# Splitting the probability-transpose blocks, their SBUF moves and the query column order into two-tile groups

A Trainium2 kernel in raw Bass, reviewed for correctness before it was run.

## The reference

~~~python
import numpy as np
import jax
import jax.numpy as jnp
def _softmax(x, axis=-1):
    return jax.nn.softmax(x, axis=axis)
def _gelu(x):
    return jax.nn.gelu(x, approximate=True)
def _silu(x):
    return jax.nn.silu(x)
def _sigmoid(x):
    return jax.nn.sigmoid(x)
def _layernorm(x, axis=-1, eps=1e-05):
    m = jnp.mean(x, axis=axis, keepdims=True)
    v = jnp.var(x, axis=axis, keepdims=True)
    return (x - m) / jnp.sqrt(v + eps)
def _scatter_add(tgt, idx, src, axis=0):
    return tgt.at[idx].add(src)
def _segment_sum(src, seg, n):
    return jax.ops.segment_sum(src, seg, n)
kernel_name = 'mk_xattn_seq_d1_seqx_r2_d3dc25'
def setup_inputs(seed: int=0):
    np.random.seed(seed)
    _w = jnp.asarray
    def _rec_inputs():
        import jax
        import jax.numpy as jnp
        _rk = jax.random.key(seed)
        x = -0.0003929 + 0.9999 * jax.random.normal(jax.random.fold_in(_rk, 1), (8, 512, 1024), jnp.float32)
        _lenS = 512 - jax.random.randint(jax.random.fold_in(_rk, 7), (8,), 0, max(1, 512 // 4) + 1, jnp.int32)
        _lenS2 = 512 - jax.random.randint(jax.random.fold_in(_rk, 8), (8,), 0, max(1, 512 // 4) + 1, jnp.int32)
        _ctx_2048P = jax.random.normal(jax.random.fold_in(_rk, 11), (8, 16, 1024), jnp.float32)
        _ctx_2048c = jax.random.dirichlet(jax.random.fold_in(_rk, 511), 0.3 * jnp.ones((16,), jnp.float32), (8, 512))
        _ctx_2048t = jnp.einsum('bsk,bkd->bsd', _ctx_2048c, _ctx_2048P)
        _ctx_2048t = _ctx_2048t * jax.lax.rsqrt(jnp.mean(jnp.square(_ctx_2048t)) + 1e-12) * 0.953939
        ctx_2048 = 2.81802e-05 + 1.00001 * (_ctx_2048t + 0.3 * jax.random.normal(jax.random.fold_in(_rk, 611), (8, 512, 1024), jnp.float32))
        return (x, ctx_2048)
    x, ctx_2048 = _rec_inputs()
    def _L0_xattn_setup():
        import jax, jax.numpy as jnp
        import numpy as np
        B, C1, C2, N = (8, 512, 512, 1024)
        D = C2 // 8
        key = jax.random.key(seed)
        ks = jax.random.split(key, 8)
        s1 = 1.0 / np.sqrt(C1)
        s2 = 1.0 / np.sqrt(C2)
        return {'x1': jax.random.normal(ks[0], (B, C1, N), jnp.float32), 'x2': jax.random.normal(ks[1], (B, C2, N), jnp.float32), 'Wq': jax.random.uniform(ks[2], (D, C1), jnp.float32, -s1, s1), 'bq': jax.random.uniform(ks[3], (D,), jnp.float32, -s1, s1), 'Wk': jax.random.uniform(ks[4], (D, C2), jnp.float32, -s2, s2), 'bk': jax.random.uniform(ks[5], (D,), jnp.float32, -s2, s2), 'Wv': jax.random.uniform(ks[6], (C1, C2), jnp.float32, -s2, s2), 'bv': jax.random.uniform(ks[7], (C1,), jnp.float32, -s2, s2)}
    _L0_xattn_all = _L0_xattn_setup()
    _L0_xattn_in = {k: v for k, v in _L0_xattn_all.items() if k in ('Wq', 'bq', 'Wk', 'bk', 'Wv', 'bv')}
    del _L0_xattn_all
    return {'x': x, 'ctx_2048': ctx_2048, 'L0_xattn_Wq': _L0_xattn_in['Wq'], 'L0_xattn_bq': _L0_xattn_in['bq'], 'L0_xattn_Wk': _L0_xattn_in['Wk'], 'L0_xattn_bk': _L0_xattn_in['bk'], 'L0_xattn_Wv': _L0_xattn_in['Wv'], 'L0_xattn_bv': _L0_xattn_in['bv']}
def reference(x, ctx_2048, L0_xattn_Wq, L0_xattn_bq, L0_xattn_Wk, L0_xattn_bk, L0_xattn_Wv, L0_xattn_bv):
    import jax
    import jax.numpy as jnp
    def _L0_xattn_ref(x1, x2, Wq, bq, Wk, bk, Wv, bv):
        import jax, jax.numpy as jnp
        import numpy as np
        B, C1, C2, N = (8, 512, 512, 1024)
        D = C2 // 8
        q = jnp.einsum('bcn,dc->bnd', x1, Wq) + bq
        k = jnp.einsum('bcn,dc->bdn', x2, Wk) + bk[:, None]
        v = jnp.einsum('bcn,dc->bdn', x2, Wv) + bv[:, None]
        attn = jax.nn.softmax(jnp.einsum('bnd,bdm->bnm', q, k), axis=2)
        attn_out = jnp.einsum('bcm,bnm->bcn', v, attn)
        return attn_out + x1
    x = _L0_xattn_ref(x, ctx_2048, L0_xattn_Wq, L0_xattn_bq, L0_xattn_Wk, L0_xattn_bk, L0_xattn_Wv, L0_xattn_bv)
    return x
_drawn_inputs = setup_inputs
def setup_inputs(seed=0):
    import zlib
    import numpy as np
    out = dict(_drawn_inputs(seed))
    spreads = {}
    factors = {'L0_xattn_bq': 2.746, 'L0_xattn_bk': 8.0}
    for name, (base, spread) in spreads.items():
        noise = np.random.default_rng([zlib.crc32(name.encode()), seed]).standard_normal(out[name].shape)
        drawn = base * np.exp(spread * noise) if base else spread * noise
        out[name] = jnp.asarray(drawn.astype(out[name].dtype))
    for name, factor in factors.items():
        out[name] = (out[name] * factor).astype(out[name].dtype)
    return out
~~~

## The kernel before

This version passed the check below.

Parts that the change does not touch are left out, as marked.

~~~python
from contextlib import ExitStack
import concourse.bass as bass
from concourse import mybir
F32 = mybir.dt.float32
F32R = mybir.dt.float32r
ACT = mybir.ActivationFunctionType
ALU = mybir.AluOpType
AX_X = mybir.AxisListType.X
B, C, N, D = 8, 512, 1024, 64
P = 128
KT = C // P
CT = C // P
MT = N // P
HALVES = 2
NH = N // HALVES
NT = NH // P
ST = HALVES * NT
OG = HALVES * CT
ACC = MT + OG
BANKS = 4
OUTS = 4
WARM = 4
WARM_COLS = 256
Q = 32
NQ = P // Q
PAIRS = MT // 2
DVE_PAIRS = PAIRS // 2 + PAIRS
MOVED = NQ * NQ * 16
V_BANK0 = (0, 1, 2, 3, 0, 1, 0, 1)
Q_BANK = 3
OUT_BANK = (2, 3, 0, 1)
V_BANK = (2, 3, 0, 1, 2, 3, 0, 1)
ROW_PARTS = 11
ROW_PART = {"out00": 1, "out02": 2, "q": 3, "out10": 4, "k_low": 5, "k_high": 6, "out12": 7,
            "v0": 8, "v2": 9, "v4": 10, "v6": 11}
LAST_MS = 2
VW = C - D
L_MOVES = 2 * NQ * 16
QH = NH // 2
HEAD = KT * P * N
TAIL = KT * P * NH
WKQ = P * C
def build(nc, x1_d, x2_d, bq_d, bk_d, bv_d, front_d, out_d):
    head_d = front_d[0:HEAD].rearrange("(k p n) -> k p n", k=KT, p=P)
    wkq_d = front_d[HEAD:HEAD + WKQ].rearrange("(p n) -> p n", p=P)
    tail_d = front_d[HEAD + WKQ:HEAD + WKQ + TAIL].rearrange("(j p n) -> j p n", j=KT // 2, p=P)
    with ExitStack() as ctx:
        def sb(name, shape, dt):
            return ctx.enter_context(nc.sbuf_tensor(name, shape, dt))
        def psum(name, shape):
            return ctx.enter_context(nc.psum_tensor(name, shape, F32))
        def sem(name):
            return ctx.enter_context(nc.semaphore(name))
        stage1 = sb("stage1", [P, KT, N], F32)
        stage2 = sb("stage2", [P, KT, N], F32)
        xs_hi = sb("xs_hi", [P, KT, N], F32R)
        xs_lo = sb("xs_lo", [P, KT, N], F32R)
        vt_hi = sb("vt_hi", [P, MT, C], F32R)
        vt_lo = sb("vt_lo", [P, MT, C], F32R)
        probs = sb("probs", [P, 2, N], F32)
        blocks = sb("blocks", [P, NQ, MT, NT, Q], F32)
        pt_raw = sb("pt_raw", [P, NQ, MT, P], F32)
        pt_hi = sb("pt_hi", [P, MT, NH], F32R)
        pt_lo = sb("pt_lo", [P, MT, NH], F32R)
        q_st = sb("q_st", [P, N], F32R)
        q_dup = sb("q_dup", [P, N], F32R)
        v_sum = sb("v_sum", [P, C], F32)
        k_hh = sb("k_hh", [P, N], F32R)
        k_ll = sb("k_ll", [P, N], F32R)
        sums = sb("sums", [P, N], F32)
        full = sums[0:D, :]
        cross = sums[D:2 * D, :]
        o_sb = sb("o_sb", [P, OUTS, NH], F32)
        wv_hi = sb("wv_hi", [P, KT, C], F32R)
        wv_lo = sb("wv_lo", [P, KT, C], F32R)
        wq_s = sb("wq_s", [P, KT, P], F32R)
        wk_s = sb("wk_s", [P, KT, 3 * D], F32R)
        ident = sb("ident", [P, P], F32)
        bias_q = sb("bias_q", [D, 1], F32)
        bias_k = sb("bias_k", [D, 1], F32)
        bias_v = sb("bias_v", [P, CT], F32)
        negmax = sb("negmax", [P, ST], F32)
        rowsum = sb("rowsum", [P, ST], F32)
        inv = sb("inv", [P, ST], F32)
        v_part = sb("v_part", [P, 2, MT, Q], F32)
        pt_rows = pt_raw[:].rearrange("p i m r -> p m i r")
        raw = pt_raw[:].rearrange("p i m r -> p (i m r)")
        heads = raw.rearrange("p (k n) -> p k n", k=KT)
        head_raw = heads[:, :, 0:NH]
        wv_raw = heads[:, :, NH:N]
        tail_raw = stage2[:, 0:KT // 2, :].rearrange("p j (i n) -> p (j i) n", i=2)
        wk_raw = v_sum[:, 0:KT * D].rearrange("p (k d) -> p k d", d=D)
        wq_raw = v_sum[:, KT * D:2 * KT * D].rearrange("p (k d) -> p k d", d=D)
        probs0 = blocks[:].rearrange("p j m t r -> p (j m t r)").rearrange("p (t n) -> p t n", t=NT)
        probs1 = raw.rearrange("p (t n) -> p t n", t=NT)
        x0_hi = pt_hi[:].rearrange("p (k a) n -> p k (a n)", k=KT)
        x0_lo = pt_lo[:].rearrange("p (k a) n -> p k (a n)", k=KT)
        part_blocks = cross.rearrange("p (j m r) -> p j m r", j=NQ, m=MT)
        wk_both = wk_s[:, :, 0:2 * D]
        wk_v = wk_s[:, :, D:3 * D]
        acc_ps = psum("acc_ps", [P, BANKS, NH])
        s_ps = psum("s_ps", [P, 2, 2, NH])
        s_wkq = sem("s_wkq")
        s_bk = sem("s_bk")
        s_bqv = sem("s_bqv")
        s_in1 = [sem(f"s_in1_{k}") for k in range(KT)]
        s_in2 = [sem(f"s_in2_{k}") for k in range(KT)]
        s_res = [sem(f"s_res_{i}") for i in range(OUTS)]
        s_out = [sem(f"s_out_{i}") for i in range(OUTS)]
        s_moved = sem("s_moved")
        s_zero = sem("s_zero")
        s_head = [sem(f"s_head_{k}") for k in range(KT)]
        s_tail = [sem(f"s_tail_{j}") for j in range(KT // 2)]
        s_headhi0 = sem("s_headhi0")
        s_headhi = sem("s_headhi")
        s_headlo = sem("s_headlo")
        s_xhi_a = sem("s_xhi_a")
        s_xlo_a = sem("s_xlo_a")
        s_ka = sem("s_ka")
        s_kcross_a = sem("s_kcross_a")
        s_ksum_a = sem("s_ksum_a")
        s_kcopy = sem("s_kcopy")
        s_qa = sem("s_qa")
        s_qcross_a = sem("s_qcross_a")
        s_qsum_a = sem("s_qsum_a")
# ... lines 126 to 145 left out
        s_ksum = sem("s_ksum")
        s_qhi = sem("s_qhi")
        s_qlo = sem("s_qlo")
        s_qdup_hi = sem("s_qdup_hi")
        s_qdup_lo = sem("s_qdup_lo")
# ... lines 151 to 156 left out
        s_norm = sem("s_norm")
        s_blk = sem("s_blk")
        s_phi = sem("s_phi")
        s_plo = sem("s_plo")
# ... lines 161 to 172 left out
        s_kpre = sem("s_kpre")
        s_khalf = sem("s_khalf")
        s_part = sem("s_part")
        s_part_moved = sem("s_part_moved")
        s_vlo = sem("s_vlo")
        block = ctx.enter_context(nc.Block())
        def first_probs(t):
            return probs0[:, t, :] if t < NT else probs1[:, t - NT, :]
        def t_banks(t):
            return acc_ps[:, 2:4, :] if t < 2 else s_ps[:, t % 2, :, :]
        def turned(t):
            return t_banks(t).rearrange("p a (m r) -> p (a m) r", r=Q)
        def pt_tile(pt, t):
            return pt.rearrange("p m (i t r) -> p t (m i) r", i=NQ, t=NT)[:, t, :, :]
        def turned_blocks(i):
            return blocks[:, :, :, i, :].rearrange("p j m r -> p m j r")
        def pair(pt, j):
            return pt[:, 2 * j:2 * j + 2, :].rearrange("p m (i r) -> p m i r", r=P)
        def by_rows(x, h):
            return x[:, h * NH:(h + 1) * NH].rearrange("p (i t r) -> p t i r", i=NQ, t=NT)
        def tiles(x, h):
            return x[:, h * NH:(h + 1) * NH].rearrange("p (t i r) -> p t i r", i=NQ, t=NT)
        def half_of(b, h):
            return b * HALVES + h
        @block.sync
        def _(sp):
            def load_x1(b, k):
                sp.dma_start(stage1[:, k, :], x1_d[b, k * P:(k + 1) * P, :]).then_inc(s_in1[k], 16)
            def load_x2(b, k):
                sp.dma_start(stage2[:, k, :], x2_d[b, k * P:(k + 1) * P, :]).then_inc(s_in2[k], 16)
            def residual(b, h, c):
                sp.dma_start(o_sb[:, c, :],
                             x1_d[b, c * P:(c + 1) * P, h * NH:(h + 1) * NH]).then_inc(s_res[c], 16)
            def next_residual(b, h, c):
                sp.wait_ge(s_out[c], half_of(b, h) * 16)
                residual(b, h, c)
            def store(b, h, c):
                sp.wait_ge(s_acc, b * ACC + BANKS + MT + h * CT + c + 1)
                sp.dma_start(out_d[b, c * P:(c + 1) * P, h * NH:(h + 1) * NH],
                             o_sb[:, c, :]).then_inc(s_out[c], 16)
            def store_halves(b, c):
                for i in range(2):
                    sp.wait_ge(s_end, i + 1)
                    sp.dma_start(out_d[b, c * P:(c + 1) * P, NH + i * QH:NH + (i + 1) * QH],
                                 o_sb[:, c, i * QH:(i + 1) * QH]).then_inc(s_out[c], 16)
            def move(b, h):
                sp.wait_ge(s_blk, half_of(b, h) * NT + NT)
                for step in range(NQ):
                    for i in range(NQ):
                        j = (i + step) % NQ
                        sp.dma_start(pt_raw[j * Q:(j + 1) * Q, i, :, :],
                                     blocks[i * Q:(i + 1) * Q, j, :, :, :].rearrange("p m t r -> p m (t r)")
                                     ).then_inc(s_moved, 16)
            def move_part(b, first):
                sp.wait_ge(s_part, b)
                if not first:
                    sp.wait_ge(s_vlo, b * MT - MT)
                for i in range(2):
                    for j in range(NQ):
                        sp.dma_start(v_part[j * Q:(j + 1) * Q, i, :, :],
                                     part_blocks[i * Q:(i + 1) * Q, j, :, :]).then_inc(s_part_moved, 16)
            def next_x1(b, k):
                sp.wait_ge((s_x1lo_e, s_x1lo_o)[k % 2], b * 2 - 2 + k // 2 + 1)
                load_x1(b, k)
            def next_x2(b, k):
                sp.wait_ge((s_x2lo_e, s_x2lo_o)[k % 2], b * 2 - 2 + k // 2 + 1)
                load_x2(b, k)
            def batch(b, last, first=False):
                nb = b + 1
                if not last:
                    for k in range(KT):
                        next_x1(nb, k)
                    for k in (0, 2, 1, 3):
                        next_x2(nb, k)
                move(b, 1)
                store(b, 0, 0)
                store(b, 0, 1)
                next_residual(b, 1, 0)
                for c in (2, 3):
                    store(b, 0, c)
                    next_residual(b, 1, c - 1)
                next_residual(b, 1, 3)
                if not last:
                    move_part(nb, first)
                store(b, 1, 0)
                store(b, 1, 1)
                if last:
                    store(b, 1, 2)
                    store_halves(b, 3)
                    return
                next_residual(nb, 0, 0)
                next_residual(nb, 0, 1)
                store(b, 1, 2)
                store(b, 1, 3)
                move(nb, 0)
                next_residual(nb, 0, 2)
                next_residual(nb, 0, 3)
            def head(k):
                sp.dma_start(heads[:, k, :], head_d[k, :, :]).then_inc(s_head[k], 16)
            def tail(j):
                sp.dma_start(stage2[:, j, :], tail_d[j, :, :]).then_inc(s_tail[j], 16)
            head(0)
            head(1)
            sp.dma_start(v_sum[:], wkq_d).then_inc(s_wkq, 16)
            tail(0)
            head(2)
            head(3)
            tail(1)
            load_x1(0, 0)
            sp.dma_start(bias_k[:], bk_d.rearrange("(d a) -> d a", a=1)).then_inc(s_bk, 16)
            for k in range(1, KT):
                load_x1(0, k)
            sp.dma_start(bias_q[:], bq_d.rearrange("(d a) -> d a", a=1)).then_inc(s_bqv, 16)
            sp.dma_start(bias_v[:], bv_d.rearrange("(p c) -> p c", p=P)).then_inc(s_bqv, 16)
            for c in range(CT):
                residual(0, 0, c)
            sp.wait_ge(s_x2lo_e, 2)
            sp.wait_ge(s_x2lo_o, 2)
            batch(0, False, first=True)
            with sp.Fori(1, B - 1) as b:
                batch(b, False)
            batch(B - 1, True)
            for i in range(OUTS):
                sp.wait_ge(s_out[i], 16 * B * HALVES + (16 if i == CT - 1 else 0))
        @block.gpsimd
        def _(pool):
            def low(out, src, hi):
                return nc.gpsimd.tensor_tensor(out, src, hi.bitcast(F32), ALU.subtract)
            nc.gpsimd.memset(ident[:], 0.0).then_inc(s_zero, 1)
            pool.wait_ge(s_zero, 1)
# ... lines 303 to 312 left out
            pool.wait_ge(s_wqlo, 1)
            for h in range(HALVES):
                first_k_copies(h)
            pool.wait_ge(s_kcopy, 4)
# ... lines 317 to 326 left out
            def p_lo(b, j):
                pool.wait_ge(s_phi, half_of(b, 0) * PAIRS + j + 1)
                low(pair(pt_lo, j), pt_rows[:, 2 * j:2 * j + 2, :, :], pair(pt_hi, j)).then_inc(s_plo_odd, 1)
            def x1_lo(b, k):
                pool.wait_ge(s_x1hi, b * KT + k + 1)
# ... lines 332 to 338 left out
            def rest(b):
# ... lines 340 to 346 left out
                for m in range(4, MT):
                    v_low(b, m)
            pool.wait_ge(s_norm, NT)
            pool.wait_ge(s_qhi, 1)
            nc.gpsimd.tensor_copy(q_dup[D:2 * D, NH:N], q_st[0:D, NH:N].bitcast(F32)).then_inc(s_qdup_b, 1)
            pool.wait_ge(s_qdup_b, 1)
            pool.wait_ge(s_qlo, 1)
            nc.gpsimd.tensor_copy(q_dup[0:D, NH:N], q_st[D:2 * D, NH:N].bitcast(F32)).then_inc(s_qdup_b, 1)
            pool.wait_ge(s_qdup_b, 2)
            for k in range(KT - 1):
# ... lines 357 to 363 left out
        def _(act):
            def copy(out, in_):
                return nc.scalar.activation(out, in_, ACT.Copy)
            def round_x1(b, k):
                act.wait_ge(s_in1[k], b * 16 + 16)
                copy(xs_hi[:, k, :], stage1[:, k, :]).then_inc(s_x1hi, 1)
            def round_x2(b, k):
                act.wait_ge(s_in2[k], b * 16)
                copy(xs_hi[:, k, :], stage2[:, k, :]).then_inc(s_x2hi, 1)
            def cross_rows(slot):
                return copy(cross[:], s_ps[D:2 * D, slot, :, :].rearrange("p a n -> p (a n)"))
            def q_cross(b, first):
                act.wait_ge(s_q, b + 1)
# ... lines 377 to 379 left out
            def first_cross(bank, h):
                return copy(cross[:, h * NH:(h + 1) * NH], bank)
            def first_k_cross_a():
                act.wait_ge(s_ka, 1)
# ... lines 384 to 387 left out
            def first_k_high(h):
                act.wait_ge((s_ksum_a, s_ksum)[h], 1)
                cols = slice(h * NH, (h + 1) * NH)
                copy(k_hh[0:D, cols], full[:, cols]).then_inc(s_khi, 1)
            def first_q_cross_a():
                act.wait_ge(s_ksum_a, 1)
                act.wait_ge(s_qa, 1)
                first_cross(s_ps[D:2 * D, 1, 0, :], 0).then_inc(s_qcross_a, 1)
            def first_q_cross_b():
                act.wait_ge(s_ksum, 1)
                act.wait_ge(s_q, 1)
                first_cross(acc_ps[D:2 * D, Q_BANK, :], 1).then_inc(s_qcross, 1)
            def first_q_high_a():
                act.wait_ge(s_qsum_a, 1)
                copy(tiles(q_st[0:D, :], 0), by_rows(full, 0)).then_inc(s_qhi_a, 1)
            def first_q_high_b():
                act.wait_ge(s_qsum, 1)
                copy(tiles(q_st[0:D, :], 1), by_rows(full, 1)).then_inc(s_qhi, 1)
            def q_high(b):
                act.wait_ge(s_qsum, b + 1)
                for h in range(HALVES):
                    copy(tiles(q_st[0:D, :], h), by_rows(full, h)).then_inc(s_qhi, 1)
            def q_second(b):
                act.wait_ge(s_qhi, b * 2 + 1)
                copy(q_dup[D:2 * D, :], q_st[0:D, :].bitcast(F32)).then_inc(s_qdup_hi, 1)
                act.wait_ge(s_qlo, b * 2 + 1)
                copy(q_dup[0:D, :], q_st[D:2 * D, :].bitcast(F32)).then_inc(s_qdup_lo, 1)
            def k_lower(b):
                act.wait_ge(s_qlo, b * 2 + 1)
                act.wait_ge(s_klow, b)
                nc.scalar.activation(full[:], s_ps[0:D, 0, :, :].rearrange("p a n -> p (a n)"), ACT.Identity,
                                     bias=bias_k[:, 0:1]).then_inc(s_kpre, 1)
            def k_high(b):
                act.wait_ge(s_ksum, b + 1)
                for h in range(HALVES):
                    cols = slice(h * NH, (h + 1) * NH)
                    copy(k_hh[h * D:(h + 1) * D, cols], full[:, cols]).then_inc(s_khi, 1)
            def first_exp(t):
                act.wait_ge(s_max, t + 1)
# ... lines 427 to 433 left out
            def exp(b, t):
                act.wait_ge(s_max, b * ST + t + 1)
                act.wait_ge(s_blk, b * ST + t - 1)
                nc.scalar.activation(probs[:, t % 2, :], s_ps[:, t % 2, :, :].rearrange("p a n -> p (a n)"),
                                     ACT.Exp, bias=negmax[:, t:t + 1],
                                     accum_out=rowsum[:, t:t + 1]).then_inc(s_exp, 1)
            def scale(b, t):
                act.wait_ge(s_inv, b * ST + t + 1)
                nc.scalar.activation(probs[:, t % 2, :], probs[:, t % 2, :], ACT.Copy,
                                     scale=inv[:, t:t + 1]).then_inc(s_norm, 1)
            def first_v_hi(m):
                act.wait_ge(s_v, m + 1)
                copy(vt_hi[:, m, :], acc_ps[:, V_BANK0[m], :]).then_inc(s_vhi, 1)
            def v_hi(b, m):
                act.wait_ge(s_v, b * MT + m - m % 2 + 2)
                copy(vt_hi[:, m, :], acc_ps[:, V_BANK[m], :]).then_inc(s_vhi, 1)
            def p_hi(b, h, j):
                if j == 0:
                    act.wait_ge(s_moved, half_of(b, h) * MOVED)
                if j < PAIRS - 1:
                    act.wait_ge(s_used, half_of(b, h) * (PAIRS - 1) - (PAIRS - 1) + j + 1)
                else:
                    act.wait_ge(s_o, half_of(b, h) * CT)
                copy(pair(pt_hi, j), pt_rows[:, 2 * j:2 * j + 2, :, :]).then_inc(s_phi, 1)
            def v_phase(b):
                exp(b, 4)
                exp(b, 5)
                for m in range(4):
                    v_hi(b, m)
                for j in range(PAIRS):
                    p_hi(b, 0, j)
                exp(b, 6)
                v_hi(b, 4)
                v_hi(b, 5)
# ... lines 468 to 470 left out
            def batch(b, last, first=False):
                nb = b + 1
                if first:
                    round_x1(nb, 3)
                else:
                    if not last:
                        round_x1(nb, 0)
# ... lines 478 to 489 left out
                if last:
                    return
                q_second(nb)
                k_lower(nb)
                k_high(nb)
                for t in range(NT):
                    exp(nb, t)
                    scale(nb, t)
                v_phase(nb)
            def first_p_hi(t):
                act.wait_ge(s_blk, t + 1)
                copy(pt_tile(pt_hi, t), turned(t)).then_inc(s_phi, 1)
            def head_hi(k):
                act.wait_ge(s_head[k], 16)
                copy(xs_hi[:, k, 0:NH], head_raw[:, k, :]).then_inc(s_headhi, 1)
            def tail_hi(k):
                act.wait_ge(s_tail[k // 2], 16)
                copy(xs_hi[:, k, NH:N], tail_raw[:, k, :]).then_inc(s_x2hi, 1)
            def weight_hi(k):
                act.wait_ge(s_head[k], 16)
                copy(wv_hi[:, k, :], wv_raw[:, k, :]).then_inc(s_wvhi, 1)
            def first_x1_hi(k):
                act.wait_ge(s_in1[k], 16)
                copy(x0_hi[:, k, :], stage1[:, k, :]).then_inc(s_x1hi, 1)
            def first_x1_hi_a(k):
                act.wait_ge(s_in1[k], 16)
                copy(x0_hi[:, k, 0:NH], stage1[:, k, 0:NH]).then_inc(s_xhi_a, 1)
            def first_x1_hi_b(k):
                act.wait_ge(s_in1[k], 16)
                copy(x0_hi[:, k, NH:N], stage1[:, k, NH:N]).then_inc(s_x1hi, 1)
            act.wait_ge(s_head[0], 16)
            copy(wv_hi[:, 0, 0:C // 2], wv_raw[:, 0, 0:C // 2]).then_inc(s_wvhi, 1)
            copy(xs_hi[:, 0, P:NH], head_raw[:, 0, P:NH]).then_inc(s_headhi, 1)
            head_hi(1)
            weight_hi(1)
            act.wait_ge(s_wkq, 16)
            copy(wk_s[:, :, D:2 * D], wk_raw).then_inc(s_wkhi, 1)
            copy(wq_s[:, :, 0:D], wq_raw).then_inc(s_wqhi, 1)
            tail_hi(0)
            tail_hi(1)
# ... lines 530 to 582 left out
        def _(dve):
            def sub(out, a, hi):
                return nc.vector.tensor_tensor(out, a, hi.bitcast(F32), ALU.subtract)
            def join(bias, slot):
                return nc.vector.scalar_tensor_tensor(
                    out=full[:], in0=s_ps[0:D, slot, :, :].rearrange("p a n -> p (a n)"), scalar=bias[:, 0:1],
                    in1=cross[:], op0=ALU.add, op1=ALU.add)
            def q_sum(b):
                dve.wait_ge(s_qcross, b + 1)
                join(bias_q, 0).then_inc(s_qsum, 1)
            def first_join(bank, bias, h):
                cols = slice(h * NH, (h + 1) * NH)
                return nc.vector.scalar_tensor_tensor(out=full[:, cols], in0=bank, scalar=bias[:, 0:1],
                                                      in1=cross[:, cols], op0=ALU.add, op1=ALU.add)
            def first_k_sum_a():
# ... lines 598 to 602 left out
                first_join(s_ps[0:D, 0, 1, :], bias_k, 1).then_inc(s_ksum, 1)
            def first_q_sum_a():
                dve.wait_ge(s_bqv, 2 * 16)
                dve.wait_ge(s_klo, 1)
                dve.wait_ge(s_qcross_a, 1)
                first_join(s_ps[0:D, 1, 0, :], bias_q, 0).then_inc(s_qsum_a, 1)
            def first_q_sum_b():
                dve.wait_ge(s_klo, 2)
                dve.wait_ge(s_qcross, 1)
                first_join(acc_ps[0:D, Q_BANK, :], bias_q, 1).then_inc(s_qsum, 1)
            def first_q_low_a():
                dve.wait_ge(s_qhi_a, 1)
                sub(tiles(q_st[D:2 * D, :], 0), by_rows(full, 0), tiles(q_st[0:D, :], 0)).then_inc(s_qlo_a, 1)
            def first_q_low_b():
                dve.wait_ge(s_qhi, 1)
                sub(tiles(q_st[D:2 * D, :], 1), by_rows(full, 1), tiles(q_st[0:D, :], 1)).then_inc(s_qlo, 1)
            def first_k_low(h):
                dve.wait_ge(s_khi, h + 1)
                cols = slice(h * NH, (h + 1) * NH)
                sub(k_ll[0:D, cols], full[:, cols], k_hh[0:D, cols]).then_inc(s_klo, 1)
            def q_low(b):
                for h in range(HALVES):
                    dve.wait_ge(s_qhi, b * 2 + h)
                    sub(tiles(q_st[D:2 * D, :], h), by_rows(full, h), tiles(q_st[0:D, :], h)).then_inc(s_qlo, 1)
            def k_sum(b):
                dve.wait_ge(s_kpre, b)
                dve.wait_ge(s_k, b + 1)
                nc.vector.tensor_tensor(full[:], s_ps[0:D, 1, :, :].rearrange("p a n -> p (a n)"), full[:],
                                        ALU.add).then_inc(s_khalf, 1)
                dve.wait_ge(s_khalf, b)
                nc.vector.tensor_tensor(full[:], s_ps[D:2 * D, 1, :, :].rearrange("p a n -> p (a n)"), full[:],
                                        ALU.add).then_inc(s_ksum, 1)
            def turn_part(b):
                nc.vector.transpose(part_blocks.rearrange("p j m r -> p m j r"),
                                    s_ps[D:2 * D, 0, :, :].rearrange("p a n -> p (a n)")
                                    .rearrange("p (m j r) -> p m j r", j=NQ, r=Q)).then_inc(s_part, 1)
            def k_low(b):
                for h in range(HALVES):
                    dve.wait_ge(s_khi, b * 2 + h + 1)
                    cols = slice(h * NH, (h + 1) * NH)
                    sub(k_ll[h * D:(h + 1) * D, cols], full[:, cols], k_hh[h * D:(h + 1) * D, cols]).then_inc(s_klo, 1)
            def low_x1(b, k):
                dve.wait_ge(s_x1hi, b * KT + k + 1)
                sub(xs_lo[:, k, :], stage1[:, k, :], xs_hi[:, k, :]).then_inc(s_x1lo_o, 1)
            def low_x2(b, k):
                dve.wait_ge(s_x2hi, b * KT + (1 if k == 0 else 4 if k == 3 else 3))
                sub(xs_lo[:, k, :], stage2[:, k, :], xs_hi[:, k, :]).then_inc((s_x2lo_e, s_x2lo_o)[k % 2], 1)
            def neg_max(b, t):
                dve.wait_ge(s_s, b * ST + t + 1)
# ... lines 652 to 656 left out
            def normalise(b, t):
                dve.wait_ge(s_exp, b * ST + t + 1)
                nc.vector.reciprocal(inv[:, t:t + 1], rowsum[:, t:t + 1]).then_inc(s_inv, 1)
                dve.wait_ge(s_inv, b * ST + t + 1)
                nc.vector.tensor_scalar(probs[:, t % 2, :], probs[:, t % 2, :], inv[:, t:t + 1], None,
                                        ALU.mult).then_inc(s_norm, 1)
            def first_normalise(t):
                inverse(t)
                dve.wait_ge(s_inv, t + 1)
                nc.vector.tensor_scalar(probs0[:, t, :], probs0[:, t, :], inv[:, t:t + 1], None,
                                        ALU.mult).then_inc(s_norm, 1)
            def first_turn(t):
                dve.wait_ge(s_norm, t + 1)
                nc.vector.transpose(turned_blocks(t - NT),
                                    first_probs(t).rearrange("p (m j r) -> p m j r", j=NQ, r=Q)).then_inc(s_blk, 1)
            def turn(b, t):
                h, i = t // NT, t % NT
                if i == 0:
                    dve.wait_ge(s_moved, half_of(b, h) * MOVED - MOVED)
                dve.wait_ge(s_norm, b * ST + t + 1)
                nc.vector.transpose(turned_blocks(i),
                                    probs[:, t % 2, :].rearrange("p (m j r) -> p m j r", j=NQ, r=Q)).then_inc(s_blk, 1)
            def first_v_lo(m):
                dve.wait_ge(s_vhi, m + 1)
                sub(vt_lo[:, m, :], acc_ps[:, V_BANK0[m], :], vt_hi[:, m, :]).then_inc(s_acc, 1)
            def v_lo(b, m):
                dve.wait_ge(s_vhi, b * MT + m + 1)
                sub(vt_lo[:, m, :], acc_ps[:, V_BANK[m], :], vt_hi[:, m, :]).then_inc(s_acc, 1)
            def p_lo(b, h, j):
                dve.wait_ge(s_phi, half_of(b, h) * PAIRS + j + 1)
                sub(pair(pt_lo, j), pt_rows[:, 2 * j:2 * j + 2, :, :], pair(pt_hi, j)).then_inc(s_plo, 1)
            def out(b, h, c, alone=False):
                dve.wait_ge(s_o, b * OG + h * CT + (c + 1 if alone else c - c % 2 + 2))
                dve.wait_ge(s_res[c], half_of(b, h) * 16 + 16)
                nc.vector.scalar_tensor_tensor(
                    out=o_sb[:, c, :], in0=acc_ps[:, OUT_BANK[c], :], scalar=bias_v[:, c:c + 1],
# ... lines 693 to 722 left out
            def batch(b, last, first=False):
                nb = b + 1
                dve.wait_ge(s_plo_odd, b * 2 + 2)
                if first:
                    first_turn(7)
                else:
                    turn(b, 7)
                if not last:
                    if first:
                        dve.wait_ge(s_x1lo_o, 3)
                    else:
                        low_x1(nb, 1)
                    low_x1(nb, 3)
# ... lines 736 to 749 left out
                if last:
                    for c in range(CT):
                        out(b, 1, c, alone=True)
                    out_end(b)
                    return
                dve.wait_ge(s_qlo, nb * 2 + 1)
                k_sum(nb)
                turn_part(nb)
# ... lines 758 to 775 left out
            def first_p_lo(t):
                dve.wait_ge(s_phi, t + 1)
                sub(pt_tile(pt_lo, t), turned(t), pt_tile(pt_hi, t)).then_inc((s_plo, s_plo_odd)[t % 2], 1)
            def first_hi():
                dve.wait_ge(s_head[0], 16)
                nc.vector.tensor_copy(xs_hi[:, 0, 0:P], head_raw[:, 0, 0:P]).then_inc(s_headhi0, 1)
                nc.vector.tensor_copy(wv_hi[:, 0, C // 2:C], wv_raw[:, 0, C // 2:C]).then_inc(s_headhi0, 1)
            def head_lo(k):
                dve.wait_ge(s_headhi, k + 1)
                if k == 0:
                    dve.wait_ge(s_headhi0, 2)
                sub(xs_lo[:, k, 0:NH], head_raw[:, k, :], xs_hi[:, k, 0:NH]).then_inc(s_headlo, 1)
            def tail_lo(k):
                dve.wait_ge(s_x2hi, k + 1)
                sub(xs_lo[:, k, NH:N], tail_raw[:, k, :], xs_hi[:, k, NH:N]).then_inc((s_x2lo_e, s_x2lo_o)[k % 2], 1)
            def weight_lo(k):
                dve.wait_ge(s_wvhi, k + 1)
                sub(wv_lo[:, k, :], wv_raw[:, k, :], wv_hi[:, k, :]).then_inc(s_wvlo, 1)
            def first_x1_lo(k):
                dve.wait_ge(s_x1hi, k + 1)
                sub(x0_lo[:, k, :], stage1[:, k, :], x0_hi[:, k, :]).then_inc(s_x1lo_e, 1)
            def first_x1_lo_a(k):
                if k == 1:
                    dve.wait_ge(s_x1hi, 2)
                else:
                    dve.wait_ge(s_xhi_a, k - 1)
                sub(x0_lo[:, k, 0:NH], stage1[:, k, 0:NH], x0_hi[:, k, 0:NH]).then_inc(s_xlo_a, 1)
            def first_x1_lo_b(k):
                dve.wait_ge(s_x1hi, k + 1)
                sub(x0_lo[:, k, NH:N], stage1[:, k, NH:N], x0_hi[:, k, NH:N]).then_inc((s_x1lo_e, s_x1lo_o)[k % 2], 1)
            nc.vector.memset(negmax[:], 0.0).then_inc(s_acc, BANKS)
            first_hi()
# ... lines 808 to 811 left out
            dve.wait_ge(s_wkhi, 1)
            sub(wk_s[:, :, 0:D], wk_raw, wk_s[:, :, D:2 * D]).then_inc(s_wklo, 1)
            tail_lo(0)
            tail_lo(1)
# ... lines 816 to 869 left out
        def _(pe):
            def row_part(b, name):
                return b * ROW_PARTS + ROW_PART[name]
            def scores(t):
                rows = q_st[:, t * P:(t + 1) * P]
                for h in range(HALVES):
                    cols = slice(h * NH, (h + 1) * NH)
                    nc.tensor.matmul(s_ps[:, t % 2, h, :], rows, k_hh[:, cols], start=True, stop=False)
                    mm = nc.tensor.matmul(s_ps[:, t % 2, h, :], rows, k_ll[:, cols], start=False, stop=True)
                mm.then_inc(s_s, 1)
            def scores_rows(t):
                rows = slice(t * P, (t + 1) * P)
                for q_top, q_low, k in ((q_st, q_dup, k_hh), (q_dup, q_st, k_hh), (q_st, q_dup, k_ll)):
                    nc.tensor.matmul(s_ps[:, t % 2, 0, :], q_top[0:D, rows], k[0:D, 0:NH],
                                     start=(q_top is q_st and k is k_hh), stop=(k is k_ll))
                    mm = nc.tensor.matmul(s_ps[:, t % 2, 1, :], q_low[D:2 * D, rows], k[D:2 * D, NH:N],
                                          start=(q_top is q_st and k is k_hh), stop=(k is k_ll))
                mm.then_inc(s_s, 1)
            def scores_first(b, t):
                if t == 0:
                    pe.wait_ge(s_qsum, b + 1)
                    pe.wait_ge(s_qlo, b * 2 + 1)
                    pe.wait_ge(s_qdup_hi, b)
                    pe.wait_ge(s_qdup_lo, b)
                    pe.wait_ge(s_klo, b * 2 + 2)
                    pe.wait_ge(s_part, b)
                else:
                    pe.wait_ge(s_ksum, b + 1)
                scores_rows(t)
# ... lines 899 to 904 left out
            def v_rows(m, swap, k):
                for x, w in ((xs_hi, wv_hi), (xs_lo, wv_hi), (xs_hi, wv_lo)):
                    width = VW if x is xs_lo else C
                    for side in range(2):
                        rows, tile = slice(side * D, side * D + D), m + (side + swap) % 2
                        mm = nc.tensor.matmul(acc_ps[:, V_BANK[tile], 0:width],
                                              x[rows, k, tile * P:(tile + 1) * P], w[rows, k, 0:width],
                                              start=(swap == 0 and k == 0 and x is xs_hi and w is wv_hi),
                                              stop=(swap == 1 and k == KT - 1 and w is wv_lo))
                        if swap == 1 and k == KT - 1 and w is wv_lo:
# ... lines 915 to 1089 left out
            def first_turn(t):
# ... lines 1091 to 1096 left out
                for m in range(MT):
                    mm = nc.tensor.transpose(t_banks(t)[:, m // NT, (m % NT) * P:(m % NT + 1) * P],
                                             probs0[:, t, m * P:(m + 1) * P], ident[:])
                mm.then_inc(s_blk, 1)
            def first_k(k, h):
                for part, x in enumerate((xs_hi, xs_lo)):
                    mm = nc.tensor.matmul(s_ps[:, 0, h, :], wk_both[:, k, :], x[:, k, h * NH:(h + 1) * NH],
                                          start=(k == 0 and part == 0), stop=(k == KT - 1 and part == 1))
                if k == KT - 1:
                    mm.then_inc((s_ka, s_k)[h], 1)
            def first_v_term(k, x, w, rest=None):
                for m in range(BANKS):
                    if m == 1 and rest is not None:
# ... lines 1110 to 1220 left out
_INS = ["x", "ctx_2048", "L0_xattn_Wq", "L0_xattn_bq", "L0_xattn_Wk", "L0_xattn_bk", "L0_xattn_Wv", "L0_xattn_bv"]
def kernel(**inputs):
# ... lines 1223 to 1243 left out
    args = [nc.dram_tensor(name, a.shape, _mybir.dt.from_np(a.dtype), kind="ExternalInput").ap()
            for name, a in arrays.items()]
    out = nc.dram_tensor("out_dram", (B, C, N), F32, kind="ExternalOutput").ap()
# ... lines 1247 to 1250 left out
~~~

## The change

The change splits each half's transposed probabilities into two "duos" of two score tiles, so that the partition-shuffling DMAs for the first duo can start after two turns instead of four. `blocks` and `pt_raw` gain a leading duo dimension, and `s_moved` becomes one semaphore per duo. The query columns are permuted with `duo_tiles`/`duo_rows`, so `pt_hi` and `pt_lo` still come out in original column order. The moves for the next batch's first half are also issued ahead of the last two output stores.

~~~diff
--- before.py
+++ after.py
@@ -25,8 +25,10 @@
 NQ = P // Q
 PAIRS = MT // 2
 DVE_PAIRS = PAIRS // 2 + PAIRS
 MOVED = NQ * NQ * 16
+DUOS = NT // 2
+W = 2 * Q
 V_BANK0 = (0, 1, 2, 3, 0, 1, 0, 1)
 Q_BANK = 3
 OUT_BANK = (2, 3, 0, 1)
 V_BANK = (2, 3, 0, 1, 2, 3, 0, 1)
@@ -57,10 +59,10 @@
         xs_lo = sb("xs_lo", [P, KT, N], F32R)
         vt_hi = sb("vt_hi", [P, MT, C], F32R)
         vt_lo = sb("vt_lo", [P, MT, C], F32R)
         probs = sb("probs", [P, 2, N], F32)
-        blocks = sb("blocks", [P, NQ, MT, NT, Q], F32)
-        pt_raw = sb("pt_raw", [P, NQ, MT, P], F32)
+        blocks = sb("blocks", [P, DUOS, NQ, MT, 2, Q], F32)
+        pt_raw = sb("pt_raw", [P, DUOS, NQ, MT, W], F32)
         pt_hi = sb("pt_hi", [P, MT, NH], F32R)
         pt_lo = sb("pt_lo", [P, MT, NH], F32R)
         q_st = sb("q_st", [P, N], F32R)
         q_dup = sb("q_dup", [P, N], F32R)
@@ -82,17 +84,17 @@
         negmax = sb("negmax", [P, ST], F32)
         rowsum = sb("rowsum", [P, ST], F32)
         inv = sb("inv", [P, ST], F32)
         v_part = sb("v_part", [P, 2, MT, Q], F32)
-        pt_rows = pt_raw[:].rearrange("p i m r -> p m i r")
-        raw = pt_raw[:].rearrange("p i m r -> p (i m r)")
+        pt_rows = pt_raw[:].rearrange("p a i m r -> p m (a i) r")
+        raw = pt_raw[:].rearrange("p a i m r -> p (a i m r)")
         heads = raw.rearrange("p (k n) -> p k n", k=KT)
         head_raw = heads[:, :, 0:NH]
         wv_raw = heads[:, :, NH:N]
         tail_raw = stage2[:, 0:KT // 2, :].rearrange("p j (i n) -> p (j i) n", i=2)
         wk_raw = v_sum[:, 0:KT * D].rearrange("p (k d) -> p k d", d=D)
         wq_raw = v_sum[:, KT * D:2 * KT * D].rearrange("p (k d) -> p k d", d=D)
-        probs0 = blocks[:].rearrange("p j m t r -> p (j m t r)").rearrange("p (t n) -> p t n", t=NT)
+        probs0 = blocks[:].rearrange("p a j m t r -> p (a j m t r)").rearrange("p (t n) -> p t n", t=NT)
         probs1 = raw.rearrange("p (t n) -> p t n", t=NT)
         x0_hi = pt_hi[:].rearrange("p (k a) n -> p k (a n)", k=KT)
         x0_lo = pt_lo[:].rearrange("p (k a) n -> p k (a n)", k=KT)
         part_blocks = cross.rearrange("p (j m r) -> p j m r", j=NQ, m=MT)
@@ -106,9 +108,9 @@
         s_in1 = [sem(f"s_in1_{k}") for k in range(KT)]
         s_in2 = [sem(f"s_in2_{k}") for k in range(KT)]
         s_res = [sem(f"s_res_{i}") for i in range(OUTS)]
         s_out = [sem(f"s_out_{i}") for i in range(OUTS)]
-        s_moved = sem("s_moved")
+        s_moved = [sem(f"s_moved_{a}") for a in range(DUOS)]
         s_zero = sem("s_zero")
         s_head = [sem(f"s_head_{k}") for k in range(KT)]
         s_tail = [sem(f"s_tail_{j}") for j in range(KT // 2)]
         s_headhi0 = sem("s_headhi0")
@@ -184,15 +186,21 @@
             return t_banks(t).rearrange("p a (m r) -> p (a m) r", r=Q)
         def pt_tile(pt, t):
             return pt.rearrange("p m (i t r) -> p t (m i) r", i=NQ, t=NT)[:, t, :, :]
         def turned_blocks(i):
-            return blocks[:, :, :, i, :].rearrange("p j m r -> p m j r")
+            return blocks[:, i // 2, :, :, i % 2, :].rearrange("p j m r -> p m j r")
         def pair(pt, j):
-            return pt[:, 2 * j:2 * j + 2, :].rearrange("p m (i r) -> p m i r", r=P)
+            return pt[:, 2 * j:2 * j + 2, :].rearrange("p m (i r) -> p m i r", r=W)
         def by_rows(x, h):
             return x[:, h * NH:(h + 1) * NH].rearrange("p (i t r) -> p t i r", i=NQ, t=NT)
         def tiles(x, h):
             return x[:, h * NH:(h + 1) * NH].rearrange("p (t i r) -> p t i r", i=NQ, t=NT)
+        def duo_rows(x, t, h=None):
+            part = x if h is None else x[:, h * NH:(h + 1) * NH]
+            return part.rearrange("p (a i t r) -> p t a i r", i=NQ, t=2, r=Q)[:, t, :, :, :]
+        def duo_tiles(x, t, h=None):
+            part = x if h is None else x[:, h * NH:(h + 1) * NH]
+            return part.rearrange("p (a t i r) -> p t a i r", i=NQ, t=2, r=Q)[:, t, :, :, :]
         def half_of(b, h):
             return b * HALVES + h
         @block.sync
         def _(sp):
@@ -214,16 +222,16 @@
                 for i in range(2):
                     sp.wait_ge(s_end, i + 1)
                     sp.dma_start(out_d[b, c * P:(c + 1) * P, NH + i * QH:NH + (i + 1) * QH],
                                  o_sb[:, c, i * QH:(i + 1) * QH]).then_inc(s_out[c], 16)
-            def move(b, h):
-                sp.wait_ge(s_blk, half_of(b, h) * NT + NT)
+            def move(b, h, a):
+                sp.wait_ge(s_blk, half_of(b, h) * NT + 2 * a + 2)
                 for step in range(NQ):
                     for i in range(NQ):
                         j = (i + step) % NQ
-                        sp.dma_start(pt_raw[j * Q:(j + 1) * Q, i, :, :],
-                                     blocks[i * Q:(i + 1) * Q, j, :, :, :].rearrange("p m t r -> p m (t r)")
-                                     ).then_inc(s_moved, 16)
+                        sp.dma_start(pt_raw[j * Q:(j + 1) * Q, a, i, :, :],
+                                     blocks[i * Q:(i + 1) * Q, a, j, :, :, :].rearrange("p m t r -> p m (t r)")
+                                     ).then_inc(s_moved[a], 16)
             def move_part(b, first):
                 sp.wait_ge(s_part, b)
                 if not first:
                     sp.wait_ge(s_vlo, b * MT - MT)
@@ -243,9 +251,10 @@
                     for k in range(KT):
                         next_x1(nb, k)
                     for k in (0, 2, 1, 3):
                         next_x2(nb, k)
-                move(b, 1)
+                for a in range(DUOS):
+                    move(b, 1, a)
                 store(b, 0, 0)
                 store(b, 0, 1)
                 next_residual(b, 1, 0)
                 for c in (2, 3):
@@ -261,11 +270,12 @@
                     store_halves(b, 3)
                     return
                 next_residual(nb, 0, 0)
                 next_residual(nb, 0, 1)
+                for a in range(DUOS):
+                    move(nb, 0, a)
                 store(b, 1, 2)
                 store(b, 1, 3)
-                move(nb, 0)
                 next_residual(nb, 0, 2)
                 next_residual(nb, 0, 3)
             def head(k):
                 sp.dma_start(heads[:, k, :], head_d[k, :, :]).then_inc(s_head[k], 16)
@@ -401,13 +411,14 @@
                 act.wait_ge(s_qsum_a, 1)
                 copy(tiles(q_st[0:D, :], 0), by_rows(full, 0)).then_inc(s_qhi_a, 1)
             def first_q_high_b():
                 act.wait_ge(s_qsum, 1)
-                copy(tiles(q_st[0:D, :], 1), by_rows(full, 1)).then_inc(s_qhi, 1)
+                copy(duo_tiles(q_st[0:D, :], 0, 1), duo_rows(full, 0, 1))
+                copy(duo_tiles(q_st[0:D, :], 1, 1), duo_rows(full, 1, 1)).then_inc(s_qhi, 1)
             def q_high(b):
                 act.wait_ge(s_qsum, b + 1)
-                for h in range(HALVES):
-                    copy(tiles(q_st[0:D, :], h), by_rows(full, h)).then_inc(s_qhi, 1)
+                for t in range(2):
+                    copy(duo_tiles(q_st[0:D, :], t), duo_rows(full, t)).then_inc(s_qhi, 1)
             def q_second(b):
                 act.wait_ge(s_qhi, b * 2 + 1)
                 copy(q_dup[D:2 * D, :], q_st[0:D, :].bitcast(F32)).then_inc(s_qdup_hi, 1)
                 act.wait_ge(s_qlo, b * 2 + 1)
@@ -448,9 +459,10 @@
                 act.wait_ge(s_v, b * MT + m - m % 2 + 2)
                 copy(vt_hi[:, m, :], acc_ps[:, V_BANK[m], :]).then_inc(s_vhi, 1)
             def p_hi(b, h, j):
                 if j == 0:
-                    act.wait_ge(s_moved, half_of(b, h) * MOVED)
+                    for a in range(DUOS):
+                        act.wait_ge(s_moved[a], half_of(b, h) * MOVED)
                 if j < PAIRS - 1:
                     act.wait_ge(s_used, half_of(b, h) * (PAIRS - 1) - (PAIRS - 1) + j + 1)
                 else:
                     act.wait_ge(s_o, half_of(b, h) * CT)
@@ -614,17 +626,19 @@
                 dve.wait_ge(s_qhi_a, 1)
                 sub(tiles(q_st[D:2 * D, :], 0), by_rows(full, 0), tiles(q_st[0:D, :], 0)).then_inc(s_qlo_a, 1)
             def first_q_low_b():
                 dve.wait_ge(s_qhi, 1)
-                sub(tiles(q_st[D:2 * D, :], 1), by_rows(full, 1), tiles(q_st[0:D, :], 1)).then_inc(s_qlo, 1)
+                sub(duo_tiles(q_st[D:2 * D, :], 0, 1), duo_rows(full, 0, 1), duo_tiles(q_st[0:D, :], 0, 1))
+                sub(duo_tiles(q_st[D:2 * D, :], 1, 1), duo_rows(full, 1, 1),
+                    duo_tiles(q_st[0:D, :], 1, 1)).then_inc(s_qlo, 1)
             def first_k_low(h):
                 dve.wait_ge(s_khi, h + 1)
                 cols = slice(h * NH, (h + 1) * NH)
                 sub(k_ll[0:D, cols], full[:, cols], k_hh[0:D, cols]).then_inc(s_klo, 1)
             def q_low(b):
-                for h in range(HALVES):
-                    dve.wait_ge(s_qhi, b * 2 + h)
-                    sub(tiles(q_st[D:2 * D, :], h), by_rows(full, h), tiles(q_st[0:D, :], h)).then_inc(s_qlo, 1)
+                for t in range(2):
+                    dve.wait_ge(s_qhi, b * 2 + t)
+                    sub(duo_tiles(q_st[D:2 * D, :], t), duo_rows(full, t), duo_tiles(q_st[0:D, :], t)).then_inc(s_qlo, 1)
             def k_sum(b):
                 dve.wait_ge(s_kpre, b)
                 dve.wait_ge(s_k, b + 1)
                 nc.vector.tensor_tensor(full[:], s_ps[0:D, 1, :, :].rearrange("p a n -> p (a n)"), full[:],
@@ -670,10 +684,10 @@
                 nc.vector.transpose(turned_blocks(t - NT),
                                     first_probs(t).rearrange("p (m j r) -> p m j r", j=NQ, r=Q)).then_inc(s_blk, 1)
             def turn(b, t):
                 h, i = t // NT, t % NT
-                if i == 0:
-                    dve.wait_ge(s_moved, half_of(b, h) * MOVED - MOVED)
+                if i % 2 == 0:
+                    dve.wait_ge(s_moved[i // 2], half_of(b, h) * MOVED - MOVED)
                 dve.wait_ge(s_norm, b * ST + t + 1)
                 nc.vector.transpose(turned_blocks(i),
                                     probs[:, t % 2, :].rearrange("p (m j r) -> p m j r", j=NQ, r=Q)).then_inc(s_blk, 1)
             def first_v_lo(m):
~~~

## The check

The check is the build for the chip, then a run in the instruction-level simulator with its race detector on. The run must end, and the outputs must be finite and agree with the reference within bounds. The ways it can end:

A. it passes
B. a data race: two accesses to the same memory (SBUF, PSUM or DRAM) that nothing orders, a PSUM bank conflict among them
C. a semaphore race: a wait that different increments can meet, or an increment or clear that is not ordered with a wait and can change what the wait sees
D. deadlock or hang: instructions wait on each other for ever, whether the build finds the cycle, the simulator stops, or the run times out
E. NaN or inf turns up in an output or on the way
F. wrong values: finite, but they differ from the reference by more than the check allows
G. a read of memory that was never written or still holds another tile's data, or an access out of bounds
H. the build refuses the kernel: no space, an operand or instruction that the hardware rules do not allow, or a check of the builder such as low-precision accumulation
I. the chip stops the program with an error

## The review, before the run

**Layout.**
- A move puts tile t=2a+tt, row 32i+r, into `pt_raw[.., a, i, m, 32tt+r]`. `pt_rows` merges `(a i)` (stride 2048 = 4·512), and `pair` with `r=W` lands it at column 256a+64i+32tt+r.
- `duo_rows` reads original column 256a+64i+32t+r. `duo_tiles` writes 256a+128t+32i+r, which is tile 2a+t, row 32i+r. The two agree, with four duos over N and two over a half.
- Batch 0 half 0 keeps `tiles`/`by_rows` and `pt_tile` for the PE turns, so it is consistent too.
- All operands have at most three free dimensions, and flat sizes stay at 4096.

**Counts.**
- Each `move(b, h, a)` issues 16 DMAs, so 256 = `MOVED` on `s_moved[a]` per half. Batch 0 half 0 has no move, so `half_of * MOVED` is right.
- `turn` waits for the previous half's duo before overwriting `blocks`, so two moves' increments never mix on one semaphore.
- `s_qhi` and `s_qlo` keep one count for batch 0 and two per later batch. `q_low` waits 2 then 3 at b=1, matching the parity copies.
- In `first_q_high_b` and `first_q_low_b` only the second instruction increments. Both run on one in-order queue with disjoint columns.

**Queue order on SP.** `move(nb, 0, a)` now precedes `store(b, 1, 2)` and `store(b, 1, 3)`. The turns of nb need residuals and loads issued earlier, not those stores. No cycle is visible.

**`pt_raw` in batch 0.** `probs1` tiles 4 and 5 occupy exactly duo 0. `s_blk` reaching 6 means both were read before the move overwrites them. This is safe.

**`pt_raw`, `move(nb, 0, a)`.** The half-1 `p_lo` work appears to be all on the Vector engine (`DVE_PAIRS` is 2+4) and to precede the next batch's turns there. Each of those waits on `s_phi`, so the ScalarE reads are covered as well. This is safe.

**`pt_raw`, `move(b, 1, 0)` for b ≥ 1: least trust.** Half 0 of batch b sits in `pt_raw` and has three readers:
- ScalarE `p_hi(b, 0, j)`;
- Vector `p_lo(b, 0, j)`;
- GpSimd `p_lo(b, j)`, which increments `s_plo_odd` twice per batch.

All of them read `pt_rows[:, 2 * j:2 * j + 2, :, :]`, which spans both duos.

The move's only wait is `sp.wait_ge(s_blk, half_of(b, h) * NT + 2 * a + 2)`. Before the change it needed turn 7. The Vector engine runs `dve.wait_ge(s_plo_odd, b * 2 + 2)` directly before `turn(b, 7)`, so GpSimd's reads, and ScalarE's through `s_phi`, preceded the move.

With a=0 at b=1 the wait is 8+4+2 = 14, which is turn 5. The `s_plo_odd` wait comes after that turn.

Turn 5 needs `s_norm` from exp 5 and an earlier turn-4 wait on `s_moved[0]`. ScalarE's `v_phase` issues `exp(b, 4)` and `exp(b, 5)` before any `p_hi(b, 0, j)`. Nothing in that chain includes GpSimd's `p_lo`. `s_moved[0]` reaching its value says the data arrived, not that it was consumed.

SP's preceding waits do not help. `next_x1(nb, k)` waits for 2b + k//2 + 1, which is batch b's input split, finished before q(b). `next_x2` is alike. The DMA can therefore overwrite `pt_raw[:, 0]` under readers of half 0. The same queue offers no substitute ordering, because those readers are compute engines.

`move(b, 1, 1)` waits for turn 7 and stays guarded.

The Vector `v_phase` is not shown. It could place turn 5 after its own `p_lo`, but that would still not wait for GpSimd's pair 3. A chain through PE looks closed, since PE consumes `pt_lo` only in the output matmuls, which need the later v tiles first.

**Semaphore race.** In batch 0 `s_blk` takes four PE increments and then Vector ones. The existing waits for 1 to 4 already relied on that order.

**Numerics.** No arithmetic changes.

Chances: A 8%, B 84%, C 3%, D 1%, E 0.5%, F 2%, G 0.5%, H 1%, I 0%.

Forecast: B

## The result

The version failed with a data race.

~~~text
RaceCondition: Single-core race (core 0)
WRITE(pt_raw) without proper synchronization with prior op READ(pt_raw) which is Pool instruction #27, but this WRITE is only synchronized with Pool instructions through #22. The current op is SDMA packets on HWDGE queue of SP (qSPDynamicHW) engines 0,1,2,3,4,5,6,7,8,9,10,11,12,13,14,15 (#122 on engine 0).
Prior Instruction I-545 :  PL TensorTensor wait:S[s_phi]>=10 out=[dt.float32r@pt_lo_set+1024:[[4096, 128], [1, 1024]]] in=[dt.float32@pt_raw_set+128:[[4096, 128], [64, 2], [512, 8], [1, 64]], dt.float32@pt_hi_set+1024:[[4096, 128], [1, 1024]]] op=AluOpType.subtract  update:S[s_plo_odd]++1
Current Instruction I-249 :  SP DMACopy wait:S[s_blk]>=R[SP_tmp_246] out=[dt.float32@pt_raw_set:[[4096, 32], [1, 512]]] in=[dt.float32@blocks_set:[[4096, 32], [1, 512]]] queue=qSPDynamicHW mode=Copy oob_is_err=True cce_op=AluOpType.bypass single_packet=False ant_dge_precooked=False  update:S[s_moved_0]+=16
~~~

## The repair

A later version passed the same check. Against the failing version:

~~~diff
--- before.py
+++ after.py
@@ -218,18 +218,21 @@
                 sp.wait_ge(s_acc, b * ACC + BANKS + MT + h * CT + c + 1)
                 sp.dma_start(out_d[b, c * P:(c + 1) * P, h * NH:(h + 1) * NH],
                              o_sb[:, c, :]).then_inc(s_out[c], 16)
             def store_halves(b, c):
                 for i in range(2):
                     sp.wait_ge(s_end, i + 1)
                     sp.dma_start(out_d[b, c * P:(c + 1) * P, NH + i * QH:NH + (i + 1) * QH],
                                  o_sb[:, c, i * QH:(i + 1) * QH]).then_inc(s_out[c], 16)
             def move(b, h, a):
+                if h == 1 and a == 0:
+                    sp.wait_ge(s_plo, b * DVE_PAIRS + PAIRS // 2)
+                    sp.wait_ge(s_plo_odd, b * 2 + 2)
                 sp.wait_ge(s_blk, half_of(b, h) * NT + 2 * a + 2)
                 for step in range(NQ):
                     for i in range(NQ):
                         j = (i + step) % NQ
                         sp.dma_start(pt_raw[j * Q:(j + 1) * Q, a, i, :, :],
                                      blocks[i * Q:(i + 1) * Q, a, j, :, :, :].rearrange("p m t r -> p m (t r)")
                                      ).then_inc(s_moved[a], 16)
             def move_part(b, first):
                 sp.wait_ge(s_part, b)
~~~

## Why

**The fault.** The first-duo move of a half 1 has only this guard of its own:

`sp.wait_ge(s_blk, half_of(b, h) * NT + 2 * a + 2)`

That wait shows that `blocks` is ready to be read. It does not show that the destination, `pt_raw`, is free.

**Which reader.** In the tool's report, GpSimd's I-545 waits for `s_phi` at 10. In `p_lo` the wait is `half_of(b, 0) * PAIRS + j + 1`, which is 8b + j + 1. Since j is below 4, this gives b = 1 and j = 1. The offsets agree: `pt_lo_set+1024` is 2·512 and `pt_raw_set+128` is 2·64. So the reader is GpSimd's split of pair 1 of batch 1, half 0.

**Which writer.** I-249 updates `s_moved_0`, writes columns 0 to 511 of `pt_raw` and reads columns 0 to 511 of `blocks`, each on 32 partitions from partition 0. That is the first DMA of a move with a = 0 (step 0, i = 0, j = 0). Its wait value is in a register, so it belongs to the `Fori` body. In trip b = 1 two moves have a = 0:
- `move(1, 1, 0)`, with a wait of 12 + 2 = 14;
- `move(2, 0, 0)`, with a wait of 16 + 2 = 18. Its turns follow the Vector wait on `s_plo_odd` in `batch(1)`, so it is covered.

The first is therefore the writer. The read covers columns 128 to 255 of every 512-column group, because `pt_rows` spans both duos. The two overlap at columns 128 to 255.

**What was lost.** Batch 0 gives `s_blk` 8 increments, so 14 is turn 5 of batch 1. The old `move(1, 1)` waited for 12 + 4 = 16, which is turn 7. The Vector engine runs `dve.wait_ge(s_plo_odd, b * 2 + 2)` directly before that turn. For b = 1 that is 4: two increments from `first_p_lo` in batch 0 and two from GpSimd in batch 1. Full-half granularity had thus protected `pt_raw` through a wait on another engine. Splitting the move lowered the threshold to a turn that does not follow that wait.

**The repair.** For h = 1 and a = 0 the move first waits on two semaphores.
- `sp.wait_ge(s_plo_odd, b * 2 + 2)` covers both GpSimd reads of half 0. It removes the reported race.
- `sp.wait_ge(s_plo, b * DVE_PAIRS + PAIRS // 2)` is 6b + 2. For b = 1 that is 8: six from batch 0 and the Vector engine's two half-0 pairs.

Every one of these splits waits on `s_phi`, so the ScalarE `p_hi` reads are covered as well. This is a cure, because the writer now waits on increments made by the readers themselves. `move(b, 1, 1)` follows on the same SP queue and inherits the wait. For b = 0 the values are 2 and 2, already supplied by `first_p_lo`.

The permuted query columns, the new shapes, the two `s_moved` semaphores and the earlier `move(nb, 0, a)` needed no mending. The repair leaves them as they were.

**Not settled.** The Vector `v_phase` is left out above. Whether turn 5 already followed the Vector's own half-0 splits, and so whether the `s_plo` wait was needed, cannot be read off. The report names one pair of accesses only. Pool instruction #22 is not identified either.

## On a chip

It can do harm on a chip: the Trainium skill's architecture overview calls unsynchronised access by independent engines to the same memory a real hazard, and nothing orders this DMA after the GpSimd read. If the DMA lands first, the elements of `pt_lo` computed from the overwritten bytes become half 1's raw probabilities minus half 0's high parts, which gives wrong output with no error (from the code). Whether the DMA would win on real timing is not shown.

## The review in hindsight

The review was right, in letter and in place. The deciding step was to ask what the move's wait says about `pt_raw` as a destination, and to find that the old guard came indirectly: "Before the change it needed turn 7", with the `s_plo_odd` wait in front of that turn. It then put numbers on the new threshold: "With a=0 at b=1 the wait is 8+4+2 = 14, which is turn 5". It also rejected the tempting substitute by noting that `s_moved[0]` "says the data arrived, not that it was consumed".

One detail is true but narrower than it need be. In its fallback case the review says the order "would still not wait for GpSimd's pair 3". The reported read is pair 1. A Vector split waits on `s_phi`, which ScalarE raises in the printed code, so that wait orders neither of GpSimd's pairs. The conclusion is unaffected.

## What to carry to other kernels

When a transfer is split into pieces that start earlier, list every reader of the old contents of its destination again. A late "source ready" wait may have protected the destination only because the engine that signals the source had itself waited for the readers earlier in its program order. If readers span all pieces, as `pt_rows` spans both duos here, check that the first piece is ordered after every one of them, not just after the readers of its own part. An arrival count such as `s_moved` says that data landed; it does not by itself show that the data was read.
